# A change to a kernel

A Trainium2 kernel in raw Bass. Each change is traced through the code before it is run; then its result is given, and at the end why.

## The inputs

The reference program's inputs, by name, type and shape:

~~~text
dense_ctx: float32 [2048, 16]
ids: int32 [2048, 40]
tbl_0: float32 [1250, 32]
tbl_1: float32 [1250, 32]
tbl_2: float32 [125000, 32]
tbl_3: float32 [125000, 32]
tbl_4: float32 [125000, 32]
tbl_5: float32 [1250, 32]
tbl_6: float32 [1000, 32]
tbl_7: float32 [125000, 32]
tbl_8: float32 [12500, 32]
tbl_9: float32 [12500, 32]
tbl_10: float32 [1000, 32]
tbl_11: float32 [1250, 32]
tbl_12: float32 [125000, 32]
tbl_13: float32 [1250, 32]
tbl_14: float32 [12500, 32]
tbl_15: float32 [1250, 32]
tbl_16: float32 [12500, 32]
tbl_17: float32 [12500, 32]
tbl_18: float32 [1000, 32]
tbl_19: float32 [1000, 32]
tbl_20: float32 [1250, 32]
tbl_21: float32 [1000, 32]
tbl_22: float32 [125000, 32]
tbl_23: float32 [12500, 32]
tbl_24: float32 [12500, 32]
tbl_25: float32 [1250, 32]
tbl_26: float32 [1250, 32]
tbl_27: float32 [1000, 32]
tbl_28: float32 [1250, 32]
tbl_29: float32 [12500, 32]
tbl_30: float32 [1000, 32]
tbl_31: float32 [1250, 32]
tbl_32: float32 [12500, 32]
tbl_33: float32 [1000, 32]
tbl_34: float32 [1250, 32]
tbl_35: float32 [12500, 32]
tbl_36: float32 [1000, 32]
tbl_37: float32 [12500, 32]
tbl_38: float32 [1250, 32]
tbl_39: float32 [1250, 32]
W_top1: float32 [796, 512]
b_top1: float32 [512]
W_top2: float32 [512, 256]
b_top2: float32 [256]
W_top3: float32 [256, 1]
L0_rec_bilinear_matrices: float32 [780, 32, 32]
~~~

## The kernel

This version passes the check below.

~~~python
from contextlib import ExitStack
import numpy as np
import concourse.bass as bass
from concourse import mybir
P = 128
BATCH = 2048
FIELDS = 40
EMB = 32
DENSE = 16
HID1 = 512
HID2 = 256
CHUNK = 256
BT = CHUNK // P
CHUNKS = BATCH // CHUNK
PER = P // EMB
BLOCKS = FIELDS // PER
SMALL_ROWS = 1000
SMALL = [6, 10, 18, 19, 21, 27, 30, 33]
HOT = len(SMALL) // PER
LARGE = [f for f in range(FIELDS) if f not in SMALL]
ORDER = SMALL + LARGE
GATHERED = BLOCKS - HOT
WAYS = 4
QT = 2
LAST_TARGETS = [1, 2, 3, 0, *range(HOT + 2, BLOCKS)]
GROUPS = [(n, m) for n in range(BLOCKS) for m in (LAST_TARGETS if n + 1 == BLOCKS else range(n + 1))]
NG = len(GROUPS)
FIRST = [n * (n + 1) // 2 for n in range(BLOCKS)]
def members(g):
    n, m = GROUPS[g]
    return range(PER if m < n else PER - 1)
PAIRS = [(PER * n + a, PER * m + s) for g, (n, m) in enumerate(GROUPS) for a in members(g) for s in range(PER)
         if m < n or a < s]
PLACE = {pair: k for k, pair in enumerate(PAIRS)}
WCOLS = (1 + len(PAIRS)) * EMB
PIECE = 30
PIECES = len(PAIRS) // PIECE
RAW = PIECE * EMB
RAW_RING = 8
RAW_LEAD = 3
ZK = 8
ZT = (NG + ZK - 1) // ZK
H1T = HID1 // P
H2T = HID2 // P
ROWS_PER_BLOCK = PER * BT
ROWS_OF_IDS = len(SMALL) * BT
FULL = 16
PROD_RING = 5
BURST = 4
E_RING = 4
E_USES = GATHERED // E_RING
HL_RING = 2
S_RING = 4
S_SLOT = [0, 1, 2, 3, 0, 1, 2, 0, 1, 3]
S_RANK = [S_SLOT[:n].count(S_SLOT[n]) for n in range(BLOCKS)]
S_USES = [S_SLOT.count(slot) for slot in range(S_RING)]
X_SLOTS = BLOCKS + 1
ALU = mybir.AluOpType
ACT = mybir.ActivationFunctionType
F32 = mybir.dt.float32
F32R = mybir.dt.float32r
F16 = mybir.dt.float16
I32 = mybir.dt.int32
assert len(PAIRS) == PIECE * PIECES and NG % 2 and NG % ZK == ZK - 1 and DENSE == 4 * PER and CHUNKS % 2 == 0
def x_slot(n, par):
    return par if n == 0 else n + 1
def tile_end(g, a):
    n, m = GROUPS[g]
    return (PLACE[PER * n + a, PER * m + PER - 1] + 2) * EMB
def pieces_of_tile(g, a):
    return (tile_end(g, a) - EMB - 1) // RAW + 1
SPLIT_START = 8
SPLIT_AFTER = [0] * NG
for g in range(PIECES - SPLIT_START):
    SPLIT_AFTER[2 * g + 1] = 1
SPLIT_BY = [SPLIT_START + sum(SPLIT_AFTER[:g]) for g in range(NG)]
assert all(SPLIT_BY[g] >= pieces_of_tile(g, members(g)[-1]) for g in range(NG))
assert SPLIT_BY[-1] + SPLIT_AFTER[-1] == PIECES
TURN_STEP = {4: 2, 5: 6, 6: 12, 7: 20, 8: 28, 9: 36}
FIRST_TURN_STEP = {3: 2, 4: 6, 5: 10, 6: 18, 7: 22, 8: 30, 9: 36}
NEXT_TURN_STEP = {0: 38, 1: 48, 2: 50, 3: 54}
def turns_at(step, first, last):
    own = [(0, n) for n, at in (FIRST_TURN_STEP if first else TURN_STEP).items() if at == step]
    return own + [(1, n) for n, at in NEXT_TURN_STEP.items() if at == step and not last]
def turns_by(c, step):
    own = FIRST_TURN_STEP if c == 0 else TURN_STEP
    ahead = NEXT_TURN_STEP if c + 1 < CHUNKS else {}
    return c * BLOCKS + BLOCKS - len(own) + sum(at <= step for at in [*own.values(), *ahead.values()])
LOOK_UP_STEP = {14: 0, 15: 1, 22: 2, 23: 3, 39: 4, 40: 5, 43: 6, 44: 7}
BUILD_LEAD = 3
BUILD_AFTER = {step - BUILD_LEAD: f for step, f in LOOK_UP_STEP.items()}
MASK_AFTER = {16: 0, 24: 1, 41: 2, 45: 3}
OH_RING = 2
def pairs_by(c, step):
    return (min(c + 1, CHUNKS - 1) * 2 * HOT) + (sum(at < step for at in LOOK_UP_STEP) // 2 if c + 1 < CHUNKS else 2 * HOT)
def t_slot(c, g):
    return (c * NG + g) % 3 if c + 1 < CHUNKS else 1 + g % 2
def t_free(c, g):
    return c * NG + g - (2 if c + 1 < CHUNKS else 1)
Z_TWICE = 3
def z_place(T, par):
    return T + Z_TWICE * par if T < Z_TWICE else T + Z_TWICE
def keep_step(T):
    return (T + 1) * ZK + 2
MLP_ITEMS = H1T + H2T + 1
MLP_DEPTH = [ZT] * H1T + [H1T] * H2T + [H2T]
MLP_UNITS = [(n, k) for n in range(MLP_ITEMS) for k in range(MLP_DEPTH[n])]
def dealt(units, counts):
    part, given = {step: [] for step in range(NG)}, 0
    for step, count in counts:
        part[step] = units[given:given + count]
        given += len(part[step])
    assert given == len(units)
    return part
MLP_PART = dealt(MLP_UNITS, [*zip(range(ZK - 1, NG, 4), (4, 3, 4, 3, 4, 3, 4, 3, 2, 2, 2, 2)), (NG - 2, H2T)])
LAST_PART = dealt(MLP_UNITS, zip(range(3, 28, 4), MLP_DEPTH))
OWN_FROM = 28
EARLY = [(n, k) for k in range(ZT - 1) for n in range(H1T)]
EARLY_PART = dealt(EARLY, [(step, H1T) for step in range(OWN_FROM + 3, NG, 4)])
assert all(keep_step(k) <= step for step in EARLY_PART for n, k in EARLY_PART[step])
for part in MLP_PART, LAST_PART:
    assert all(n >= H1T or k < Z_TWICE or step < keep_step(k) for step in range(NG) for n, k in part[step])
assert not any(LAST_PART[step] for step in range(OWN_FROM, NG))
def build_tower(nc, t_ids, t_hot_ids, t_hot, tables, t_m, t_w1, t_w2, t_cols, t_dense, t_ident, t_pick, t_spread, t_out, t_qp, t_rows):
    with ExitStack() as ctx:
        def sb(name, shape, dt=F32):
            return ctx.enter_context(nc.sbuf_tensor(name, shape, dt))
        def sem(name):
            return ctx.enter_context(nc.semaphore(name))
        W = sb("W", [P, WCOLS], F32R)
        S = sb("S", [P, S_RING, PER, CHUNK], F32R)
        X = sb("X", [P, X_SLOTS, CHUNK])
        E = sb("E", [P, E_RING, BT, PER * EMB])
        HL = sb("HL", [P, HL_RING, 2, CHUNK], F32R)
        T = sb("T", [P, len(SMALL), QT, 2, P], F32R)
        qp = sb("qp", [P, 2, 2, 2, CHUNK], F16)
        apart = sb("apart", [P, QT, CHUNK], F16)
        oh = sb("oh", [P, OH_RING, QT, CHUNK], F32R)
        picked = sb("picked", [P, PER, CHUNK])
        prod = sb("prod", [P, PROD_RING, PER, CHUNK])
        z = sb("z", [P, ZT + Z_TWICE, CHUNK])
        stage = sb("stage", [P, ZT * HID1 + H1T * HID2])
        cols = sb("cols", [P, H1T + 2 * H2T + 2 * QT + 1])
        dense = sb("dense", [P, CHUNK])
        idx = [sb(f"idx{p}", [P, BT * GATHERED * PER], I32) for p in range(2)]
        ident = sb("ident", [P, P])
        picks = sb("picks", [P, 3 * EMB - PER])
        h1 = sb("h1", [P, H1T, CHUNK])
        h2 = sb("h2", [P, H2T, CHUNK])
        y = sb("y", [1, CHUNK])
        b1, b2, w3 = cols[:, 0:H1T], cols[:, H1T:H1T + H2T], cols[:, H1T + H2T:H1T + 2 * H2T]
        first_col = H1T + 2 * H2T
        q_of, minus_q, way_of = (cols[:, first_col:first_col + QT], cols[:, first_col + QT:first_col + 2 * QT],
                                 cols[:, first_col + 2 * QT:])
        pick, place = picks[:, 0:2 * EMB - PER], picks[:, 2 * EMB - PER:]
        w1 = stage[:, 0:ZT * HID1].rearrange("p (t h) -> p t h", t=ZT)
        w2 = stage[:, ZT * HID1:].rearrange("p (t h) -> p t h", t=H1T)
        half = [slice(s * (P // 2), (s + 1) * (P // 2)) for s in range(2)]
        raw = [stage[half[s % 2], s // 2 * RAW:(s // 2 + 1) * RAW] for s in range(RAW_RING)]
        assert RAW_RING // 2 * RAW <= ZT * HID1 + H1T * HID2
        hot_raw = z[:, 0:len(SMALL), :].rearrange("p f (t w) -> p f t w", t=QT)
        ids_int = h1[:, 0, 0:P].bitcast(I32)
        qp_int = h1[:, 1:3, 0:P].bitcast(I32)
        qp_half = h1[:, 3, 0:P].bitcast(F16).rearrange("p (w b) -> p w b", w=2)
        oh_first = W[:, WCOLS - len(SMALL) * QT * CHUNK:].rearrange("p (f t b) -> p f t b", f=len(SMALL), t=QT)
        first_ways = [qp[:, b, :, :, :].rearrange("p w f b -> p (w f) b") for b in range(HOT)]
        spread = X[0:ROWS_OF_IDS, X_SLOTS - 4:, :].rearrange("p s b -> p (s b)").bitcast(F16).rearrange("p (r b) -> p r b", b=P)
        t_ps = ctx.enter_context(nc.psum_tensor("t_ps", [P, 3, PER, CHUNK], F32))
        side_ps = ctx.enter_context(nc.psum_tensor("side_ps", [P, 2 * CHUNK], F32))
        acc_ps = ctx.enter_context(nc.psum_tensor("acc_ps", [P, 2 * CHUNK], F32))
        turn_ps, z_ps, mlp_ps = side_ps[:, 0:CHUNK], acc_ps[:, 0:CHUNK], acc_ps[:, CHUNK:]
        banks = [side_ps[:, :].rearrange("p (f b) -> p f b", f=2), t_ps[:, 2, 0:2, :]]
        hot_ids_in = sem("hot_ids_in")
        cols_in = sem("cols_in")
        consts_in = sem("consts_in")
        hot_in = [sem(f"hot_in{b}") for b in range(HOT)]
        mlp_in = sem("mlp_in")
        raw_in = [sem(f"raw_in{s}") for s in range(RAW_RING)]
        idx_in = [sem(f"idx_in{p}") for p in range(2)]
        spread_in = sem("spread_in")
        q_spread = sem("q_spread")
        way_spread = sem("way_spread")
        ways_kept = sem("ways_kept")
        qp_in = [sem(f"qp_in{p}") for p in range(2)]
        dense_in = sem("dense_in")
        gathered = [sem(f"gathered{s}") for s in range(E_RING)]
        y_out = sem("y_out")
        y_free = sem("y_free")
        qp_cut = sem("qp_cut")
        qp_made = sem("qp_made")
        qp_out = sem("qp_out")
        hot_heads = sem("hot_heads")
        hot_split = sem("hot_split")
        heads_split = sem("heads_split")
        weights_split = sem("weights_split")
        turned = sem("turned")
        turn_free = sem("turn_free")
        tails = sem("tails")
        rows_out = [sem(f"rows_out{s}") for s in range(HL_RING)]
        s_in = [sem(f"s_in{s}") for s in range(S_RING)]
        apart_done = sem("apart_done")
        oh_built = sem("oh_built")
        oh_used = sem("oh_used")
        masked = sem("masked")
        t_ready = sem("t_ready")
        mul_done = sem("mul_done")
        summed = sem("summed")
        z_kept = sem("z_kept")
        z_last = sem("z_last")
        mlp_ready = sem("mlp_ready")
        mlp_kept = sem("mlp_kept")
        def turn_of(c, n):
            return c * BLOCKS + n
        def mask_of(c, k):
            return c * 2 * HOT + k
        def look_up_of(c, f):
            return c * PER * HOT + f
        block = ctx.enter_context(nc.Block())
        @block.sync
        def _(sp):
            def load_ids(c):
                sp.dma_start(idx[c % 2][:, :], t_ids[c]).then_inc(idx_in[c % 2], FULL)
            def load_top():
                sp.wait_ge(weights_split, PIECES)
                sp.dma_start(w1, t_w1.rearrange("(t p) h -> p t h", p=P)).then_inc(mlp_in, FULL)
                sp.dma_start(w2, t_w2.rearrange("(t p) h -> p t h", p=P)).then_inc(mlp_in, FULL)
            def load_dense(c):
                sp.dma_start(dense[:, :], t_dense[c]).then_inc(dense_in, FULL)
            def load_qp(c, k):
                sp.wait_ge(masked, mask_of(c, k) - 1)
                sp.dma_start(qp[:, k % 2, :, :, :], t_qp[c, k].partition_broadcast(P)).then_inc(qp_in[k % 2], FULL)
            def load_s(c, n):
                slot, ring = S_SLOT[n], n % HL_RING
                sp.wait_ge(tails, turn_of(c, n) + 1)
                sp.dma_start(t_rows[n].rearrange("a d h b -> (a d) (h b)"),
                             HL[:, ring, :, :].rearrange("p h b -> p (h b)").bitcast(F32)).then_inc(rows_out[ring], FULL)
                sp.wait_ge(rows_out[ring], (turn_of(c, n) // HL_RING + 1) * FULL)
                if S_RANK[n]:
                    before = max(m for m in range(n) if S_SLOT[m] == slot)
                    sp.wait_ge(t_ready, c * NG + FIRST[before] + before + 1)
                elif c:
                    before = max(m for m in range(BLOCKS) if S_SLOT[m] == slot)
                    sp.wait_ge(t_ready, (c - 1) * NG + FIRST[before] + before + 1)
                for quadrant in range(P // EMB):
                    sp.dma_start(S[quadrant * EMB:(quadrant + 1) * EMB, slot, :, :].bitcast(F32),
                                 t_rows[n, :, :, quadrant % 2].rearrange("a d b -> d a b")).then_inc(s_in[slot], FULL)
            def store_y(c):
                sp.wait_ge(mlp_kept, (c + 1) * MLP_ITEMS)
                sp.dma_start(t_out[c], y[:, :]).then_inc(y_out, FULL)
            def free_y(c):
                sp.wait_ge(y_out, (c + 1) * FULL)
                sp.sem_inc(y_free, 1)
            sp.dma_start(ids_int, t_hot_ids).then_inc(hot_ids_in, FULL)
            load_ids(0)
            sp.dma_start(spread.rearrange("p r b -> p (r b)"), t_spread).then_inc(spread_in, FULL)
            sp.dma_start(cols[:, :], t_cols).then_inc(cols_in, FULL)
            sp.sem_inc(y_free, 1)
            sp.wait_ge(qp_made, 2)
            for w in range(2):
                sp.dma_start(t_qp[:, :, w].rearrange("c k f (h y) -> (c k) (f h y)", y=P), qp_half[:, w, :]).then_inc(qp_out, FULL)
            sp.dma_start(picks[:, :], t_pick).then_inc(consts_in, FULL)
            sp.dma_start(ident[:, :], t_ident).then_inc(consts_in, FULL)
            for n in range(HOT + 2):
                load_s(0, n)
                if n == 1:
                    load_ids(1)
                    load_dense(0)
            sp.wait_ge(qp_out, 2 * FULL)
            load_qp(1, 0)
            load_qp(1, 1)
            for n in range(HOT + 2, 7):
                load_s(0, n)
            load_qp(1, 2)
            for c in range(CHUNKS):
                last = c + 1 == CHUNKS
                if c > 0:
                    if not last:
                        load_qp(c + 1, 0)
                        load_qp(c + 1, 1)
                    load_s(c, 4)
                    sp.wait_ge(z_last, c)
                    load_dense(c)
                    if c > 1:
                        free_y(c - 2)
                    load_s(c, 5)
                    load_s(c, 6)
                load_s(c, 7)
                if c > 0 and not last:
                    load_qp(c + 1, 2)
                load_s(c, 8)
                if not last:
                    load_qp(c + 1, 3)
                load_s(c, 9)
                if c == 0:
                    load_top()
                if c + 2 < CHUNKS:
                    load_ids(c + 2)
                if not last:
                    for n in range(HOT + 2):
                        load_s(c + 1, n)
                if c > 0:
                    store_y(c - 1)
            free_y(CHUNKS - 2)
            store_y(CHUNKS - 1)
            sp.wait_ge(y_out, CHUNKS * FULL)
        @block.gpsimd
        def _(pool):
            def gather_chunk(c, par, first):
                for e in range(GATHERED):
                    if e >= E_RING:
                        pool.wait_ge(turned, turn_of(c, HOT + e - E_RING) + 1)
                    elif not first:
                        pool.wait_ge(turned, turn_of(c - 1, HOT + e + E_RING) + 1)
                    for bt in range(BT):
                        for s in range(PER):
                            f = e * PER + s
                            pool.indirect_dma_start(
                                out=E[:, e % E_RING, bt, s * EMB:(s + 1) * EMB], out_offset=None,
                                in_=tables[f],
                                in_offset=bass.IndirectOffsetOnAxis(
                                    ap=idx[par][:, bt * GATHERED * PER + f:bt * GATHERED * PER + f + 1], axis=0),
                            ).then_inc(gathered[e % E_RING], FULL)
            for c in range(CHUNKS):
                pool.wait_ge(idx_in[c % 2], (c // 2 + 1) * FULL)
                gather_chunk(c, c % 2, c == 0)
        @block.tensor
        def _(pe):
            def turn(c, n, pairs, first=False):
                pe.wait_ge(masked, pairs)
                if n >= HOT:
                    e = n - HOT
                    pe.wait_ge(gathered[e % E_RING], (c * E_USES + e // E_RING + 1) * ROWS_PER_BLOCK * FULL)
                if not first:
                    pe.wait_ge(turn_free, turn_of(c, n))
                if n < HOT:
                    for s in range(PER):
                        last = pe.matmul(turn_ps[s * EMB:(s + 1) * EMB, 0:CHUNK], place, picked[:, s, :], start=True, stop=True)
                else:
                    for bt in range(BT):
                        last = pe.transpose(turn_ps[:, bt * P:(bt + 1) * P], E[:, e % E_RING, bt, :], ident[:, :])
                last.then_inc(turned, 1)
            def look_up(c, f, turns, first=False):
                k = f // 2
                if f % 2 == 0 and not first:
                    pe.wait_ge(masked, mask_of(c, k))
                elif f % 2 == 0 and k >= len(banks):
                    pe.wait_ge(masked, k - len(banks) + 1)
                if f % 2 == 0 and turns:
                    pe.wait_ge(turn_free, turns)
                pe.wait_ge(oh_built, look_up_of(c, f) + 1)
                bank = banks[k % 2 if first else 0][:, f % 2, :]
                hits = oh_first[:, f, :, :] if first else oh[:, f % OH_RING, :, :]
                terms = [(t, part) for t in range(QT) for part in range(2)]
                for t, part in terms:
                    last = pe.matmul(bank, T[:, f, t, part, :], hits[:, t, :],
                                     start=((t, part) == terms[0]), stop=((t, part) == terms[-1]))
                last.then_inc(oh_used, 1)
            def spread_ids(b, w, done):
                for r in range(b * PER * BT, (b + 1) * PER * BT):
                    f, bt = r // BT % PER, r % BT
                    last = pe.matmul(t_ps[:, w, f, bt * P:(bt + 1) * P], spread[:, r, :], qp_half[0:ROWS_OF_IDS, w, :],
                                     start=True, stop=True)
                last.then_inc(done, 1)
            def transform(c, g, par, first):
                n, m = GROUPS[g]
                if not first or g >= 3:
                    pe.wait_ge(mul_done, t_free(c, g))
                if g == FIRST[n]:
                    slot = S_SLOT[n]
                    pe.wait_ge(s_in[slot], (c * S_USES[slot] + S_RANK[n] + 1) * (P // EMB) * FULL)
                if first:
                    pe.wait_ge(weights_split, pieces_of_tile(g, members(g)[-1]))
                for a in members(g):
                    end = tile_end(g, a)
                    last = pe.matmul(t_ps[:, t_slot(c, g), a, :], W[:, end - P:end], S[:, S_SLOT[n], a, :],
                                     start=True, stop=True)
                last.then_inc(t_ready, 1)
            def sum_pairs(c, g, first):
                Z, k = g // ZK, g % ZK
                pe.wait_ge(mul_done, c * NG + g + 1)
                if k == 0:
                    if Z > 0:
                        pe.wait_ge(z_kept, c * (ZT - 1) + Z)
                    elif not first:
                        pe.wait_ge(z_last, c)
                items = (c - 1) * MLP_ITEMS + (MLP_ITEMS if g + BURST > NG else Z)
                if 0 < items and c + 1 < CHUNKS and (k == 0 or g + BURST > NG):
                    pe.wait_ge(mlp_kept, items)
                for a in members(g):
                    peers = [h for h in range(Z * ZK, min((Z + 1) * ZK, NG)) if a in members(h)]
                    last = pe.matmul(acc_ps[a * EMB:(a + 1) * EMB, 0:CHUNK],
                                     pick[:, EMB - PER - PER * k:2 * EMB - PER - PER * k],
                                     prod[:, g % PROD_RING, a, :], start=(g == peers[0]), stop=(g == peers[-1]), skip_group_check=True)
                last.then_inc(summed, 1)
            def mlp_matmul(done, par, n, k, step):
                last_chunk = done + 1 == CHUNKS
                bank = t_ps[:, 0, 0, :] if last_chunk else mlp_ps
                if not last_chunk:
                    pe.wait_ge(z_kept, done * (ZT - 1) + (step - 1) // ZK)
                if n == 0 and k == 0:
                    pe.wait_ge(mlp_in, 2 * FULL)
                    pe.wait_ge(z_kept, done * (ZT - 1))
                    pe.wait_ge(z_last, done)
                if n > 0 and k == 0:
                    pe.wait_ge(mlp_kept, (done - 1) * MLP_ITEMS + n)
                if n < H1T:
                    out, weights, x = bank, w1[:, k, n * P:(n + 1) * P], z[:, z_place(k, par), :]
                elif n < H1T + H2T:
                    m = n - H1T
                    out, weights, x = bank, w2[:, k, m * P:(m + 1) * P], h1[:, k, :]
                else:
                    out, weights, x = bank[0:1, :], w3[:, k:k + 1], h2[:, k, :]
                last = pe.matmul(out, weights, x, start=(last_chunk and k == 0), stop=(k == MLP_DEPTH[n] - 1), skip_group_check=True)
                if k == MLP_DEPTH[n] - 1:
                    last.then_inc(mlp_ready, 1)
            def own_matmul(n, k):
                if n == 0 and k == 0:
                    pe.wait_ge(mlp_kept, (CHUNKS - 1) * MLP_ITEMS)
                if n % 2 == 0:
                    if k < ZT - 1:
                        pe.wait_ge(z_kept, (CHUNKS - 1) * (ZT - 1) + k + 1)
                    else:
                        pe.wait_ge(z_last, CHUNKS)
                last = pe.matmul(t_ps[:, 0, n, :], w1[:, k, n * P:(n + 1) * P],
                                 z[:, z_place(k, (CHUNKS - 1) % 2), :], start=(k == 0 and n % 2 == 0),
                                 stop=(k == ZT - 1), skip_group_check=True)
                if k == ZT - 1:
                    last.then_inc(mlp_ready, 1)
            def chunk(c, par, first=False, last=False):
                for step in range(NG):
                    for ahead, n in turns_at(step, first, last):
                        turn(c + ahead, n, pairs_by(c, step))
                    if step in LOOK_UP_STEP and not last:
                        look_up(c + 1, LOOK_UP_STEP[step], turns_by(c, step))
                    transform(c, step, par, first)
                    if step == 1 and not first:
                        for g in range(NG // BURST * BURST, NG):
                            sum_pairs(c - 1, g, False)
                    if step % BURST == 1 and step > BURST:
                        for g in range(step - BURST - 1, step - 1):
                            sum_pairs(c, g, first)
                    if not first:
                        for n, k in (LAST_PART if last else MLP_PART)[step]:
                            mlp_matmul(c, 1 - par, n, k, step)
                    if last:
                        for n, k in EARLY_PART[step]:
                            own_matmul(n, k)
                if not first and not last:
                    pe.wait_ge(mlp_kept, c * MLP_ITEMS)
            def last_mlp():
                for g in range(NG // BURST * BURST, NG):
                    sum_pairs(CHUNKS - 1, g, False)
                for n in range(H1T):
                    own_matmul(n, ZT - 1)
                for m in range(H2T):
                    for k in range(H1T):
                        if m == 0:
                            pe.wait_ge(mlp_kept, (CHUNKS - 1) * MLP_ITEMS + k + 1)
                        last = pe.matmul(t_ps[:, 1 + m, 0, :], w2[:, k, m * P:(m + 1) * P], h1[:, k, :],
                                         start=(k == 0), stop=(k == H1T - 1))
                    last.then_inc(mlp_ready, 1)
                for k in range(H2T):
                    pe.wait_ge(mlp_kept, (CHUNKS - 1) * MLP_ITEMS + H1T + k + 1)
                    last = pe.matmul(t_ps[0:1, 1, PER // 2, :], w3[:, k:k + 1], h2[:, k, :],
                                     start=(k == 0), stop=(k == H2T - 1))
                last.then_inc(mlp_ready, 1)
            pe.wait_ge(spread_in, FULL)
            pe.wait_ge(qp_made, 2)
            for b in range(HOT):
                if b > 0:
                    pe.wait_ge(oh_built, b * PER)
                spread_ids(b, 0, q_spread)
                if b > 0:
                    pe.wait_ge(ways_kept, b)
                spread_ids(b, 1, way_spread)
                if b > 0:
                    pe.wait_ge(consts_in, 2 * FULL)
                    turn(0, b - 1, 2 * b, first=True)
                pe.wait_ge(hot_split, b + 1)
                for f in range(b * PER, (b + 1) * PER):
                    look_up(0, f, b, first=True)
            turn(0, HOT - 1, 2 * HOT)
            turn(0, HOT, 2 * HOT)
            chunk(0, 0, first=True)
            for c in range(1, CHUNKS - 1):
                chunk(c, c % 2)
            chunk(CHUNKS - 1, 1, last=True)
            last_mlp()
        @block.scalar
        def _(act):
            def load_piece(n):
                s = n % RAW_RING
                if n >= RAW_RING:
                    act.wait_ge(weights_split, n - RAW_RING + 1)
                act.dma_start(raw[s], t_m[half[s % 2], n * RAW:(n + 1) * RAW]).then_inc(raw_in[s], FULL)
            def load_hot(b):
                fields = slice(b * PER, (b + 1) * PER)
                act.dma_start(hot_raw[:, fields, :, :], t_hot[:, fields, :, :]).then_inc(hot_in[b], FULL)
            def hot_head(b):
                fields = slice(b * PER, (b + 1) * PER)
                act.wait_ge(hot_in[b], FULL)
                nc.scalar.activation(T[:, fields, :, 0, :], hot_raw[:, fields, :, :], ACT.Copy).then_inc(hot_heads, 1)
            def keep_ways(b):
                act.wait_ge(way_spread, b + 1)
                nc.scalar.activation(first_ways[b], t_ps[:, 1, :, :], ACT.Copy).then_inc(ways_kept, 1)
            def split_heads(n):
                s = n % RAW_RING
                if n + RAW_LEAD < PIECES:
                    load_piece(n + RAW_LEAD)
                act.wait_ge(raw_in[s], (n // RAW_RING + 1) * FULL)
                nc.scalar.activation(W[half[s % 2], EMB + n * RAW:EMB + (n + 1) * RAW], raw[s], ACT.Copy).then_inc(heads_split, 1)
            def keep_turned(c, n, par, first=False):
                if c and 0 < n < HOT + 2:
                    act.wait_ge(mul_done, (c - 1) * NG + GROUPS.index((BLOCKS - 1, n)) + 1)
                ring = n % HL_RING
                act.wait_ge(turned, turn_of(c, n) + 1)
                nc.scalar.activation(X[:, x_slot(n, par), :], turn_ps, ACT.Copy)
                if not first:
                    act.wait_ge(rows_out[ring], (c * (BLOCKS // HL_RING) + n // HL_RING) * FULL)
                nc.scalar.activation(HL[:, ring, 0, :], turn_ps, ACT.Copy).then_inc(turn_free, 1)
            def build(c, f):
                if f % 2 == 0:
                    act.wait_ge(qp_in[f // 2 % 2], (2 * (c - 1) + f // 4 + 1) * FULL)
                act.wait_ge(oh_used, look_up_of(c, f) - OH_RING + 1)
                act.wait_ge(oh_built, look_up_of(c, f))
                for t in range(QT):
                    last = nc.scalar.activation(apart[:, t, :], qp[:, f // 2 % 2, 0, f % 2, :], ACT.Abs, bias=minus_q[:, t:t + 1])
                last.then_inc(apart_done, 1)
                act.wait_ge(apart_done, look_up_of(c, f) - len(SMALL) + 1)
                nc.scalar.activation(oh[:, f % OH_RING, :, :], apart[:, :, :], ACT.Relu, bias=1.0, scale=-1.0).then_inc(oh_built, 1)
            def keep_z(c, par, Z):
                act.wait_ge(summed, c * NG + (Z + 1) * ZK)
                nc.scalar.activation(z[:, z_place(Z, par), :], z_ps, ACT.Copy).then_inc(z_kept, 1)
            def keep_mlp(done, n):
                act.wait_ge(mlp_ready, (done - 1) * MLP_ITEMS + n + 1)
                bank = t_ps[:, 0, 0, :] if done + 1 == CHUNKS else mlp_ps
                if n < H1T:
                    out = nc.scalar.activation(h1[:, n, :], bank, ACT.Relu, bias=b1[:, n:n + 1])
                elif n < H1T + H2T:
                    m = n - H1T
                    out = nc.scalar.activation(h2[:, m, :], bank, ACT.Relu, bias=b2[:, m:m + 1])
                else:
                    act.wait_ge(y_free, done)
                    out = nc.scalar.activation(y[:, :], bank[0:1, :], ACT.Copy)
                out.then_inc(mlp_kept, 1)
            def keep_last_mlp():
                base = (CHUNKS - 1) * MLP_ITEMS
                for n in range(H1T):
                    act.wait_ge(mlp_ready, base + n // 2 * 2 + 2)
                    nc.scalar.activation(h1[:, n, :], t_ps[:, 0, n, :], ACT.Relu, bias=b1[:, n:n + 1]).then_inc(mlp_kept, 1)
                for m in range(H2T):
                    act.wait_ge(mlp_ready, base + H1T + m + 1)
                    nc.scalar.activation(h2[:, m, :], t_ps[:, 1 + m, 0, :], ACT.Relu, bias=b2[:, m:m + 1]).then_inc(mlp_kept, 1)
                act.wait_ge(mlp_ready, base + MLP_ITEMS)
                act.wait_ge(y_free, CHUNKS)
                nc.scalar.activation(y[:, :], t_ps[0:1, 1, PER // 2, :], ACT.Copy).then_inc(mlp_kept, 1)
            def chunk(c, par, first=False, last=False):
                for step in range(NG):
                    for Z in range(ZT - 1):
                        if keep_step(Z) == step:
                            keep_z(c, par, Z)
                    for ahead, n in turns_at(step, first, last):
                        keep_turned(c + ahead, n, (par + ahead) % 2)
                    if not first:
                        for n, k in (LAST_PART if last else MLP_PART)[step]:
                            if k == MLP_DEPTH[n] - 1:
                                keep_mlp(c, n)
                    if step in BUILD_AFTER and not last:
                        build(c + 1, BUILD_AFTER[step])
                    if first:
                        for n in range(SPLIT_BY[step], SPLIT_BY[step] + SPLIT_AFTER[step]):
                            split_heads(n)
            load_hot(0)
            load_piece(0)
            load_hot(1)
            for n in range(1, RAW_LEAD):
                load_piece(n)
            hot_head(0)
            keep_ways(0)
            split_heads(0)
            hot_head(1)
            keep_ways(1)
            act.wait_ge(cols_in, FULL)
            for n in range(1, 4):
                split_heads(n)
            keep_turned(0, 0, 0, first=True)
            for n in range(4, 6):
                split_heads(n)
            keep_turned(0, 1, 0, first=True)
            for n in range(6, SPLIT_START):
                split_heads(n)
            keep_turned(0, HOT, 0)
            chunk(0, 0, first=True)
            for c in range(1, CHUNKS - 1):
                chunk(c, c % 2)
            chunk(CHUNKS - 1, 1, last=True)
            keep_last_mlp()
        @block.vector
        def _(dve):
            def split_tails(n):
                part = slice(EMB + n * RAW, EMB + (n + 1) * RAW)
                dve.wait_ge(heads_split, n + 1)
                nc.vector.tensor_tensor(W[half[1 - n % 2], part], raw[n % RAW_RING], W[half[n % 2], part].bitcast(F32),
                                        ALU.subtract).then_inc(weights_split, 1)
            def take_tails(c, n, par):
                dve.wait_ge(turn_free, turn_of(c, n) + 1)
                nc.vector.tensor_tensor(HL[:, n % HL_RING, 1, :], X[:, x_slot(n, par), :], HL[:, n % HL_RING, 0, :].bitcast(F32),
                                        ALU.subtract).then_inc(tails, 1)
            def build_first(f):
                dve.wait_ge(q_spread, f // PER + 1)
                for t in range(QT):
                    last = nc.vector.tensor_scalar(oh_first[:, f, t, :], t_ps[:, 0, f % PER, :], q_of[:, t:t + 1], None, ALU.is_equal)
                last.then_inc(oh_built, 1)
            def mask(c, k, first=False):
                dve.wait_ge(oh_used, look_up_of(c, 2 * k + 2))
                pair = slice(k % 2 * 2, k % 2 * 2 + 2)
                if first:
                    dve.wait_ge(ways_kept, k // 2 + 1)
                    ways, bank = first_ways[k // 2][:, pair, :], banks[k % 2]
                else:
                    ways, bank = qp[:, k % 2, 1, :, :], banks[0]
                nc.vector.scalar_tensor_tensor(picked[:, pair, :], ways, way_of, bank, ALU.is_equal, ALU.mult).then_inc(masked, 1)
            def hot_tail(b):
                fields = slice(b * PER, (b + 1) * PER)
                dve.wait_ge(hot_heads, b + 1)
                nc.vector.tensor_tensor(T[:, fields, :, 1, :], hot_raw[:, fields, :, :], T[:, fields, :, 0, :].bitcast(F32),
                                        ALU.subtract).then_inc(hot_split, 1)
            def multiply(c, g, par, first):
                n, m = GROUPS[g]
                dve.wait_ge(t_ready, c * NG + g + 1)
                if g >= PROD_RING or not first:
                    dve.wait_ge(summed, c * NG + g - PROD_RING + 1)
                size = len(members(g))
                nc.vector.tensor_tensor(prod[:, g % PROD_RING, 0:size, :], t_ps[:, t_slot(c, g), 0:size, :],
                                        X[:, x_slot(m, par), :].unsqueeze(1).broadcast_to([P, size, CHUNK]),
                                        ALU.mult).then_inc(mul_done, 1)
            def last_z(c, par):
                dve.wait_ge(summed, (c + 1) * NG)
                dve.wait_ge(dense_in, (c + 1) * FULL)
                nc.vector.tensor_tensor(z[:, z_place(ZT - 1, par), :], z_ps, dense[:, :],
                                        ALU.add).then_inc(z_last, 1)
            def chunk(c, par, first=False, last=False):
                for g in range(NG):
                    for ahead, n in turns_at(g, first, last):
                        take_tails(c + ahead, n, (par + ahead) % 2)
                    multiply(c, g, par, first)
                    if g == 2 and not first:
                        last_z(c - 1, 1 - par)
                    if g in MASK_AFTER and not last:
                        mask(c + 1, MASK_AFTER[g])
                    if first:
                        for n in range(SPLIT_BY[g], SPLIT_BY[g] + SPLIT_AFTER[g]):
                            split_tails(n)
            dve.wait_ge(hot_ids_in, FULL)
            nc.vector.tensor_scalar(qp_int[:, 0, :], ids_int, WAYS.bit_length() - 1, None, ALU.logical_shift_right).then_inc(qp_cut, 1)
            nc.vector.tensor_scalar(qp_int[:, 1, :], ids_int, WAYS - 1, None, ALU.bitwise_and).then_inc(qp_cut, 1)
            dve.wait_ge(qp_cut, 2)
            nc.vector.tensor_copy(qp_half[:, :, :], qp_int[:, :, :]).then_inc(qp_made, 2)
            nc.vector.memset(W[:, 0:EMB].bitcast(F32), 0.0)
            dve.wait_ge(cols_in, FULL)
            for f in range(2):
                build_first(f)
            hot_tail(0)
            for f in range(2, PER):
                build_first(f)
            split_tails(0)
            mask(0, 0, first=True)
            mask(0, 1, first=True)
            for f in range(PER, 2 * PER):
                build_first(f)
            hot_tail(1)
            for n in range(1, 3):
                split_tails(n)
            take_tails(0, 0, 0)
            mask(0, 2, first=True)
            mask(0, 3, first=True)
            for n in range(3, 5):
                split_tails(n)
            take_tails(0, 1, 0)
            for n in range(5, SPLIT_START):
                split_tails(n)
            take_tails(0, HOT, 0)
            chunk(0, 0, first=True)
            for c in range(1, CHUNKS - 1):
                chunk(c, c % 2)
            chunk(CHUNKS - 1, 1, last=True)
            last_z(CHUNKS - 1, (CHUNKS - 1) % 2)
def pair_index(i, j):
    return i * FIELDS - i * (i + 1) // 2 + j - i - 1
def laid_out(inputs):
    ids = np.asarray(inputs["ids"])
    gathered_ids = ids[:, LARGE].reshape(CHUNKS, BT, P, len(LARGE)).transpose(0, 2, 1, 3)
    arrays = {"ids": np.ascontiguousarray(gathered_ids.reshape(CHUNKS, P, BT * len(LARGE)))}
    arrays["hot_ids"] = np.ascontiguousarray(
        ids[:, SMALL].reshape(CHUNKS, BT, P, 2 * HOT, 2).transpose(0, 3, 4, 1, 2).reshape(P, P))
    hot = np.zeros((P, len(SMALL), QT, P), np.float32)
    for k, f in enumerate(SMALL):
        table = np.asarray(inputs[f"tbl_{f}"])
        rows = np.zeros((QT * P * WAYS, EMB), table.dtype)
        rows[:SMALL_ROWS] = table
        hot[:, k] = rows.reshape(QT, P, WAYS * EMB).transpose(1, 0, 2)
    arrays["hot"] = hot
    for f in LARGE:
        arrays[f"tbl_{f}"] = np.ascontiguousarray(inputs[f"tbl_{f}"])
    M = np.asarray(inputs["L0_rec_bilinear_matrices"])
    W1 = np.asarray(inputs["W_top1"])
    pairs = FIELDS * (FIELDS - 1) // 2
    def matrix(source, target):
        i, j = ORDER[source], ORDER[target]
        return M[pair_index(i, j)] if i < j else M[pair_index(j, i)].T
    m = np.stack([matrix(source, target) for source, target in PAIRS], axis=1)
    w1 = np.zeros((ZT * P, HID1), W1.dtype)
    for g, (n, b) in enumerate(GROUPS):
        for a in members(g):
            for s in range(PER):
                if b < n or a < s:
                    i, j = sorted((ORDER[PER * n + a], ORDER[PER * b + s]))
                    w1[g // ZK * P + EMB * a + PER * (g % ZK) + s] = W1[pair_index(i, j)]
    x = np.asarray(inputs["dense_ctx"])
    dense = np.zeros((CHUNKS, P, CHUNK), x.dtype)
    for r in range(DENSE):
        row = EMB * (r // PER) + PER * (NG % ZK) + r % PER
        w1[(ZT - 1) * P + row] = W1[pairs + r]
        dense[:, row, :] = x[:, r].reshape(CHUNKS, CHUNK)
    arrays["m"] = np.concatenate([m.reshape(EMB, len(PAIRS) * EMB)] * PER)
    arrays["w1"] = w1
    arrays["dense"] = dense
    arrays["w2"] = np.ascontiguousarray(inputs["W_top2"])
    lanes = np.arange(P, dtype=np.float32)[:, None]
    arrays["cols"] = np.concatenate(
        [np.concatenate([np.asarray(inputs[key]).reshape(-1, P) for key in ("b_top1", "b_top2", "W_top3")]).T]
        + [lanes + P * t for t in range(QT)] + [-lanes - P * t for t in range(QT)] + [lanes // EMB], axis=1)
    arrays["ident"] = np.eye(P, dtype=np.float32)
    picks = np.zeros((P, 3 * EMB - PER), np.float32)
    for r in range(P):
        picks[r, EMB - PER + r // EMB] = 1
        picks[r, 2 * EMB - PER + r % EMB] = 1
    arrays["picks"] = picks
    arrays["spread"] = np.repeat(np.eye(ROWS_OF_IDS, dtype=np.float16), P, axis=1)
    return arrays
def kernel(**inputs):
    import concourse.bacc as bacc
    from concourse.bass_utils import run_bass_kernel_spmd
    nc = bacc.Bacc("TRN2", target_bir_lowering=False, num_devices=1, dynamic_dma_scratch_size=4096)
    arrays = laid_out(inputs)
    ap = {name: nc.dram_tensor(f"in_{name}", a.shape, mybir.dt.from_np(a.dtype), kind="ExternalInput").ap()
          for name, a in arrays.items()}
    out = nc.dram_tensor("out_y", (CHUNKS, 1, CHUNK), F32, kind="ExternalOutput").ap()
    qp = nc.dram_tensor("qp_rows", (CHUNKS, 2 * HOT, 2, 2, CHUNK), F16, kind="Internal").ap()
    rows = nc.dram_tensor("s_rows", (BLOCKS, PER, EMB, 2, CHUNK), F32, kind="Internal").ap()
    build_tower(nc, ap["ids"], ap["hot_ids"], ap["hot"], [ap[f"tbl_{f}"] for f in LARGE], ap["m"], ap["w1"], ap["w2"],
                ap["cols"], ap["dense"], ap["ident"], ap["picks"], ap["spread"], out, qp, rows)
    result = run_bass_kernel_spmd(nc, [{f"in_{name}": a for name, a in arrays.items()}], core_ids=[0])
    return np.asarray(result.results[0]["out_y"]).reshape(BATCH, 1)
~~~

## The check

Each version is built for the chip and then run in the instruction-level simulator with its race detector on. The run must end, and the outputs must be finite and agree with the reference within bounds. A version can fail by a data race, a semaphore race, a deadlock, NaN or inf, wrong values, a read of memory that it has not written, or a refusal by the build. The simulator fills memory that was never written with NaN and refuses most reads of bytes that still belong to an earlier tile. The race detector takes semaphore waits and drains, with what follows from them, as order. Queue order serves between TensorE's matmuls and transposes, except in the row-tile case below; on another engine it does not order a compute instruction's write after an earlier compute instruction's read, whatever the distance. It also counts as data races, when nothing orders them, two engines on one PSUM bank and 32-partition quadrant, reads included; two matmuls from different row tiles of one tiling mode into one bank and quadrant; and two Pool instructions in which different Q7 cores both read or both write the same 16 partitions, the cores being counted from each operand's start partition. A wait on an engine's compute instruction covers its earlier compute instructions. Most reads of SBUF or PSUM bytes last written under another tensor's name are refused, padding included.

## Change 1, to the kernel above

~~~diff
--- before.py
+++ after.py
@@ -112,7 +112,7 @@
         given += len(part[step])
     assert given == len(units)
     return part
-MLP_PART = dealt(MLP_UNITS, [*zip(range(ZK - 1, NG, 4), (4, 3, 4, 3, 4, 3, 4, 3, 2, 2, 2, 2)), (NG - 2, H2T)])
+MLP_PART = dealt(MLP_UNITS, zip(range(BURST + 1, NG, BURST), (4, 3, 4, 3, 4, 3, 4, 3, 2, 2, 2, 2, H2T)))
 LAST_PART = dealt(MLP_UNITS, zip(range(3, 28, 4), MLP_DEPTH))
 OWN_FROM = 28
 EARLY = [(n, k) for k in range(ZT - 1) for n in range(H1T)]
@@ -396,7 +396,7 @@
                 last_chunk = done + 1 == CHUNKS
                 bank = t_ps[:, 0, 0, :] if last_chunk else mlp_ps
                 if not last_chunk:
-                    pe.wait_ge(z_kept, done * (ZT - 1) + (step - 1) // ZK)
+                    pe.wait_ge(z_kept, done * (ZT - 1) + (step - 2) // ZK)
                 if n == 0 and k == 0:
                     pe.wait_ge(mlp_in, 2 * FULL)
                     pe.wait_ge(z_kept, done * (ZT - 1))
@@ -436,11 +436,15 @@
                     if step == 1 and not first:
                         for g in range(NG // BURST * BURST, NG):
                             sum_pairs(c - 1, g, False)
+                    part = [] if first else (LAST_PART if last else MLP_PART)[step]
+                    if step % ZK == 1:
+                        for n, k in part:
+                            mlp_matmul(c, 1 - par, n, k, step)
                     if step % BURST == 1 and step > BURST:
                         for g in range(step - BURST - 1, step - 1):
                             sum_pairs(c, g, first)
-                    if not first:
-                        for n, k in (LAST_PART if last else MLP_PART)[step]:
+                    if step % ZK != 1:
+                        for n, k in part:
                             mlp_matmul(c, 1 - par, n, k, step)
                     if last:
                         for n, k in EARLY_PART[step]:
~~~

### Trace

1. The diff, in order.
   - `MLP_PART` now deals its units to steps 5, 9, …, 53 instead of 7, 11, …, 51 and 53.
   - The `z_kept` wait in `mlp_matmul` uses `(step - 2) // ZK` instead of `(step - 1) // ZK`.
   - In the PE `chunk`, MLP units at steps with `step % ZK == 1` are issued before that step's sums, and the others after them. This touches `acc_ps` (both halves), `z`, `h1`, `h2`, `z_kept`, `mlp_ready` and `mlp_kept`.

2. Counts of the deal. NG = 55, ZK = 8, ZT = 7. The units are 4·7 + 2·4 + 2 = 38. `range(5, 55, 4)` has 13 steps, and the counts sum to 28 + 8 + 2 = 38, so `given == len(units)` holds. Item 0 lies at steps 5 (k 0–3) and 9 (k 4–6), item 1 at 13 and 17, item 2 at 21 and 25, item 3 at 29 and 33, item 4 at 37 and 41, item 5 at 45 and 49, item 6 at 53. The assertion `step < keep_step(k)` is tightest for k = 3, where `keep_step` is 34 and the largest step is 33. The build-time assertions hold.

3. Is accumulation broken? Normal-chunk MLP matmuls have `start=False`, so they rely on the bits cleared by the starts in `sum_pairs`. The Trainium skill's PSUM page says that a `first_mm` clears the bits of the whole bank on the quadrants it writes. `acc_ps` is [P, 512] fp32, one bank holding both `z_ps` and `mlp_ps`. Bursts run at 5 (g 0–3), 9 (4–7), 13 (8–11), …, 53 (48–51), so starts fall at steps 5, 13, 21, 29, 37, 45 and 53. At those steps `step % 8 == 5`, so the MLP units follow the sums. Item 0 spans 5 and 9, between the clears of 5 and 13; item 5 spans 45 and 49; item 6 follows the clear of 53. No clear falls inside an item, so the sums stay right.

4. Does an MLP write meet `keep_z` on the bank? At step 9 the wait is `7 // 8 = 0` more than `done * 6`, but those units precede sums 4–7, and `keep_z(0)` waits `summed >= c*55 + 8`. The keep therefore comes after them. At step 13 the units wait for `11 // 8 = 1` kept, and sum 8 has already waited `z_kept` for Z = 1. At step 53, `51 // 8 = 6` covers all keeps. Closed by these waits.

5. Does `keep_z` overwrite an old `z` still being read? `keep_z(3)` waits for sum 31, issued at step 33 after that step's MLP units (3,4)–(3,6). The wait on `summed` covers the earlier PE reads. `last_z` of the previous chunk precedes sum 0 through `z_last`, so the step 5 units are past it too.

6. Does `keep_mlp` meet a PE write on the bank? Take chunk 1, step 9. PE issues (0,4), (0,5), (0,6); the last does `last.then_inc(mlp_ready, 1)`. ACT holds `act.wait_ge(mlp_ready, (done - 1) * MLP_ITEMS + n + 1)`, here 1, then reads `mlp_ps` over all 128 partitions into `h1[:, 0, :]`. Straight after the increment, PE runs `sum_pairs` for g = 4..7, writing `acc_ps[a * EMB:(a + 1) * EMB, 0:CHUNK]`, the same bank and the same quadrants.

7. Which wait could hold those sums back? The `mlp_kept` wait needs `k == 0 or g + BURST > NG`. For g = 4..7, k is 4..7 and g + 4 is at most 11, so it is not issued. The wait left is `mul_done >= 55 + g + 1`, at most 63. DVE's `multiply` for g = 7 needs `t_ready` 63, issued by PE at step 7, and `summed` of an earlier group; neither depends on the read of item 0. The next `mlp_kept` wait is at g = 8, step 13, four sums too late. Before the change item 0 ended at step 11, and the next write to the bank was that guarded g = 8 at step 13.

8. Does it recur? Items 1, 2, 3, 4 and 5 end at 17, 25, 33, 41 and 49, all with `step % 8 == 1`, each followed by four sums with k = 4..7. Item 6 at step 53 is followed by the guarded end-of-chunk wait. The last chunk uses `LAST_PART` at steps 3..27 with residues 3 or 7 and bank `t_ps`, so it keeps its old order. Chunk 0 has no part.

9. Does a hang come first? At step 5 of chunk 1, `z_kept >= 6`, `z_last >= 1` and `mlp_in >= 32` all come from work of chunk 0, or from `last_z` at g = 2. Nothing there waits on item 0, so step 9 is reached.

10. Weighing: accumulation, old `z` slots and waits hold. The ACT read of `mlp_ps` against PE writes of `z_ps` in one bank is unordered from chunk 1, step 9, on every normal chunk after chunk 0. The PSUM page states that such pairs collide even on disjoint columns. The forecast is a data race through a PSUM bank conflict.

Verdict before the run: it fails with a data race (chance of passing: 3 in 100).

### Result

The version failed with a data race.

~~~text
PsumBankConflict: PSUM bank conflict (core 0): Activation READ(acc_ps) and the earlier PE WRITE(acc_ps) both use PSUM bank 7, partitions 0-31, and nothing orders them: the earlier instruction is PE instruction #621 and engine Activation is only synchronized with PE instructions through #613.
Prior Instruction I-3327 :  PE Matmult wait:S[mul_done]>=62 out=[dt.float32@acc_ps_set:[[512, 32], [1, 256]]] in=[dt.float32@prod_set+1024:[[5120, 128], [1, 256]], dt.float32@picks_set+4:[[92, 128], [1, 32]]] start_tensor_calc=False stop_tensor_calc=False tile_size=(128, 32) tile_position=(0, 0) 
Current Instruction I-8600 : ACT Activation wait:S[mlp_ready]>=1 out=[dt.float32@h1_set:[[1024, 128], [1, 256]]] in=[dt.float32@acc_ps_set+256:[[512, 128], [1, 256]], dt.float32@cols_set:[[13, 128], [1, 1]], 1, 0] func=ActivationFunctionType.Relu  update:S[mlp_kept]++1
~~~

## Trying a fix

Steps 6 to 8 found it: `I-8600` reads `acc_ps` at `mlp_ready >= 1` while `I-3327`, PE instruction #621 with `mul_done >= 62`, is sum 6 on bank 7, and Activation is synchronized only through #613. Sums with k = 4 must await the item just finished, in the burst's first `sum_pairs`.

~~~diff
--- before.py
+++ after.py
@@ -384,6 +384,6 @@
                     elif not first:
                         pe.wait_ge(z_last, c)
-                items = (c - 1) * MLP_ITEMS + (MLP_ITEMS if g + BURST > NG else Z)
-                if 0 < items and c + 1 < CHUNKS and (k == 0 or g + BURST > NG):
+                items = (c - 1) * MLP_ITEMS + (MLP_ITEMS if g + BURST > NG else Z + k // BURST)
+                if 0 < items and c + 1 < CHUNKS and (k % BURST == 0 or g + BURST > NG):
                     pe.wait_ge(mlp_kept, items)
                 for a in members(g):
~~~

Sums 4, 12, …, 44 now wait for 1 to 6 kept items of the chunk, so each read of `mlp_ps` precedes the burst. The risk is deadlock. `keep_mlp` at step 9 precedes `keep_z` at step 10, and the same offset holds later. At step 49 ACT first needs `mul_done` for group 45, which needs only the sums of step 45. Earlier builds need look-ups already issued. A pass is likely. Chance of passing: 91 in 100.

The patched version passed the check.

The run confirms that the race is gone and that no deadlock took its place in the simulator; the patched version was not run on a chip. The patch cures the fault and gives up the overlap of ACT's read with the four sums that follow it (4 to 7 for item 0, and likewise up to 44 to 47 for item 5). The same wait could stand in PE's `chunk`. "needs only the sums of step 45" is false: group 45's `multiply` also needs `t_ready` from its `transform`. That `mul_done` wait stands in `keep_turned` at ACT's step 48, not at step 49; it comes before the `keep_mlp` of step 49.

## Why change 1 failed

Two engines may not use one PSUM bank and 32-partition quadrant unordered, reads included. The rule stands in the check and in the Trainium skill's PSUM page; by that page an overlap on a chip raises `PSUM_COLLISION` and returns wrong data to the reader (not run). In the passing kernel items 0 to 5 of a normal chunk ended at steps 11, 19, …, 51, which issue no sums, and item 6 ended after the sums of step 53; each time the next write to the bank first waited for `mlp_kept`.

The trace in hindsight. Steps 6 and 7 decided it. Step 2 is false in "k = 3, where `keep_step` is 34 and the largest step is 33": step 29 deals units (3,0)–(3,3), so the largest step for k = 3 is 29, and step 33 deals k 4–6. The assertion still holds. The result settles that step 9 of chunk 1 is reached without a hang. The recurrence in step 8 follows from the code; the failing run stopped at its first case, and the patched version, which guards all of them, passed.

To carry over. To carry over: when matmuls sharing a PSUM bank are reordered, check that after each group's completion increment the next PE write to a quadrant of that bank that the other engine reads still waits for that read, or that the read waits for that write and for every later one there up to the next that waits for the read, even where the columns are disjoint.
